# A change to a kernel

A Trainium2 kernel in Tile for eight cores. Each change is traced through the code before it is run; then its result is given, and at the end why.

## The inputs

From the reference program:

~~~python
kernel_name = 'mk_seq_preln_d1_jaxref_r4_7fe4c6'
~~~

The reference program's inputs, by name, type and shape, before any split over the cores:

~~~text
L0_attn_x: bfloat16 [2, 4096, 256]
L0_attn_ln1_g: bfloat16 [256]
L0_attn_ln1_b: bfloat16 [256]
L0_attn_wq: bfloat16 [256, 256]
L0_attn_wk: bfloat16 [256, 256]
L0_attn_wv: bfloat16 [256, 256]
L0_attn_wo: bfloat16 [256, 256]
L0_attn_ln2_g: bfloat16 [256]
L0_attn_ln2_b: bfloat16 [256]
L0_attn_w1: bfloat16 [256, 1024]
L0_attn_w2: bfloat16 [1024, 256]
L0_ffn_CB: bfloat16 [256, 256]
L0_ffn_SCB: bfloat16 [256]
L0_ffn_bias: bfloat16 [256]
~~~

## The kernel

This version passes the check below.

~~~python
import ml_dtypes
import numpy as np
from concourse import bass, mybir
from concourse.libnrt import ArmIdentity
from concourse.replica_groups import get_dma_mask_from_physical
BF = mybir.dt.bfloat16
F32 = mybir.dt.float32
I8 = mybir.dt.int8
AF = mybir.ActivationFunctionType
OP = mybir.AluOpType
ET = mybir.EngineType
EPS = 1e-5
def input_shard_spec():
    return {"L0_attn_x": ("core_a", ("core_b", "hbm"), None)}
def _target(arm, rank):
    base = arm.logical - arm.logical % 8
    for k in range(128):
        a = ArmIdentity(k, n=128)
        if a.logical == base + rank:
            return a.pa
    raise AssertionError
def _consts():
    ident = np.eye(128, dtype=np.float32)
    p = np.arange(128)
    blk = (p[:, None] // 16 == p[None, :] // 16).astype(np.float32)
    hm = np.zeros((128, 2, 16), np.float32)
    for c in range(2):
        hm[p, c, c * 8 + p // 16] = 1.0
    cen = np.concatenate([ident - 1.0 / 256.0, np.full((128, 128), -1.0 / 256.0, np.float32)], axis=1)
    row = (p[:, None] == 0) * np.ones((1, 128), np.float32)
    return np.concatenate([ident, blk, hm.reshape(128, -1), row, cen], axis=1).astype(ml_dtypes.bfloat16)
def _sel():
    sel = np.zeros((64, 4, 2, 128), np.float32)
    for t in range(4):
        for c in range(2):
            for d in range(128):
                sel[t * 16 + c * 8 + d // 16, t, c, d] = 1.0
    return sel.reshape(64, -1).astype(ml_dtypes.bfloat16)
def kernel(tc, ins, outs):
    nc = tc.nc
    x = ins["L0_attn_x"]
    out = outs[0]
    NT = 8
    CHUNKS = [(0, 1), (1, 2), (3, 2), (5, 2), (7, 1)]
    NCH = len(CHUNKS)
    table = nc.inline_tensor(_consts())
    seltab = nc.inline_tensor(_sel())
    with (
        tc.sbuf_pool(name="const", bufs=1) as cp,
        tc.sbuf_pool(name="act", bufs=1) as ap,
        tc.sbuf_pool(name="work", bufs=3) as wp,
        tc.psum_pool(name="ps", bufs=2) as pp,
    ):
        def mm_tile(shape, name, dt=F32):
            return pp.tile(shape, dt, name=name, tag="mm", bufs=3)
        def tp_tile(name):
            return pp.tile([128, 1024], BF, name=name, tag="tp", bufs=2)
        def ff_tile(shape, name):
            return pp.tile(shape, F32, name=name, tag="ff", bufs=3)
        kvmine = cp.tile([128, 132], F32, name="kvmine")
        kvall = cp.tile([128, 3, 132], F32, name="kvall")
        kvx = [kvmine[:, 0:128].bitcast(BF)] + [kvall[:, i, 0:128].bitcast(BF) for i in range(3)]
        recv = [cp.tile([128, 7, n, 256], BF, name=f"recv{i}") for i, (t0, n) in enumerate(CHUNKS)]
        xt = ap.tile([128, NT, 256], BF, name="xt")
        xv = x[0].rearrange("(p t) d -> p t d", p=128)
        cb = cp.tile([128, 672], BF, name="cbf")
        row1 = cb[:, 288:416]
        cen = cb[:, 416:672]
        sel = cp.tile([64, 1024], BF, name="sel")
        zsel = ap.tile([128, 2, 16], BF, name="zsel")
        hm = cb[:, 256:288].rearrange("p (c h) -> p c h", c=2)
        ident = cb[:, 0:128]
        blkm = cb[:, 128:256]
        vec = cp.tile([4, 128], BF, name="vec")
        vec2 = cp.tile([6, 128], BF, name="vec2")
        brow = cp.tile([128, 256], BF, name="brow")
        ones = cp.tile([128, 512], BF, name="ones")
        mhalf = cp.tile([128, 16], F32, name="mhalf")
        cst = cp.tile([128, 4], F32, name="cst")
        cols = cp.tile([128, 4], F32, name="cols")
        b1b = cp.tile([128, 2], BF, name="b1b")
        g2b = cp.tile([128, 4], F32, name="g2b")
        scbs = cp.tile([128, 2], F32, name="scbs")
        mv = ap.tile([128, NT, 2], F32, name="mv1")
        lg = ap.tile([128, NT], F32, name="lg")
        r01 = ap.tile([128, NT], F32, name="r01")
        tw = ap.tile([128, NT], F32, name="tw")
        rr = ap.tile([128, NT], F32, name="rr")
        shift = ap.tile([128, NT], F32, name="shift")
        n1 = ap.tile([128, NT, 256], BF, name="n1")
        uT = ap.tile([128, 2, 1024], BF, name="uT")
        phk = ap.tile([128, NT, 256], BF, name="phk")
        phq = ap.tile([128, 2, 1024], BF, name="phq")
        phn = ap.tile([128, 2, 1024], BF, name="phn")
        Gs = ap.tile([128, 2, 256], BF, name="Gs")
        bv = cp.tile([128, 2], F32, name="bv")
        Bm = cp.tile([128, 2, 128], BF, name="Bm")
        Qs = cp.tile([128, 2, 256], F32, name="Qs")
        cws = cp.tile([128, 2, 256], BF, name="cws")
        cm_ = cp.tile([128, 2], F32, name="cm_")
        cT = cp.tile([128, 2, 256], BF, name="cT")
        zall = ap.tile([128, 2], F32, name="zall")
        z2 = ap.tile([128, 2], F32, name="z2")
        zblk = ap.tile([128, 2, 128], BF, name="zblk")
        Ps = ap.tile([128, 2, 256], BF, name="Ps")
        def loadw(name, kc, n, eng):
            t = cp.tile([128, kc, n], BF, name="w_" + name)
            eng.dma_start(out=t[:], in_=ins[name][:].rearrange("(c p) n -> p c n", p=128))
            return t
        def loadv(v, i, name):
            nc.gpsimd.dma_start(out=v[2 * i:2 * i + 2, :], in_=ins[name][:].rearrange("(c d) -> c d", c=2))
        def stats1(c):
            stats(xt[:, 2 * c:2 * c + 2, :], mv[:, 2 * c:2 * c + 2, :], 2)
        def lnexp(c):
            s = slice(2 * c, 2 * c + 2)
            nc.scalar.activation(lg[:, s], mv[:, s, 1], AF.Ln, bias=cst[:, 0:1], scale=1.0 + EPS)
            nc.scalar.activation(r01[:, s], lg[:, s], AF.Exp, scale=-0.5)
        def norm1(c):
            for t in (2 * c, 2 * c + 1):
                nc.vector.tensor_scalar(n1[:, t, :], xt[:, t, :], mv[:, t, 0:1], r01[:, t:t + 1], op0=OP.subtract, op1=OP.mult)
        tps = {}
        kps = {}
        eks = {}
        def trans1(c):
            tp = tp_tile("tp")
            tps[c] = tp[:, 0:512].rearrange("p (h n) -> p h n", h=2)
            for i in range(2):
                for h in range(2):
                    nc.tensor.transpose(tps[c][:, h, 128 * i:128 * i + 128], n1[:, 2 * c + i, 128 * h:128 * h + 128], ident)
        def evac1(c):
            for h in range(2):
                if h == 1:
                    nc.vector.tensor_scalar(uT[:, h, 256 * c:256 * c + 256], tps[c][:, h, :], cols[:, h:h + 1], cols[:, 2 + h:3 + h], op0=OP.mult, op1=OP.add)
                else:
                    nc.scalar.activation(uT[:, h, 256 * c:256 * c + 256], tps[c][:, h, :], AF.Identity, bias=cols[:, 2 + h:3 + h], scale=cols[:, h:h + 1])
        def kmm1(c):
            kps[c] = mm_tile([128, 2, 256], "kp")
        def kmm(c):
            kp = kps[c]
            for i in range(2):
                nc.tensor.matmul(kp[:, i, :], row1, ones[:, 0:256], start=True, stop=False)
                for h in range(2):
                    nc.tensor.matmul(kp[:, i, :], uT[:, h, 256 * c + 128 * i:256 * c + 128 * i + 128], wk[:, h, :], start=False, stop=(h == 1))
        def kexp(c):
            eks[c] = wp.tile([128, 2, 256], BF, name="ek")
            nc.scalar.activation(eks[c][:], kps[c][:], AF.Exp, bias=cst[:, 2:3])
        def kphi(c):
            nc.vector.scalar_tensor_tensor(phk[:, 2 * c:2 * c + 2, :], kps[c][:], 1.0, eks[c][:], op0=OP.max, op1=OP.min)
        def gmm(c):
            for t in (2 * c, 2 * c + 1):
                for h in range(2):
                    nc.tensor.matmul(G[h][:], n1[:, t, 128 * h:128 * h + 128], phk[:, t, :], start=(t == 0), stop=(t == NT - 1))
        qps, eqs = {}, {}
        def qmm(n, m):
            qp = mm_tile([128, 512], "qp")
            qps[n, m] = qp
            nc.tensor.matmul(qp[:], row1, ones[:, 0:512], start=True, stop=False)
            for h in range(2):
                nc.tensor.matmul(qp[:], wq[:, h, 128 * m:128 * m + 128], uT[:, h, 512 * n:512 * n + 512], start=False, stop=(h == 1))
        def qexp(n, m):
            eqs[n, m] = wp.tile([128, 512], BF, name="eq")
            nc.scalar.activation(eqs[n, m][:], qps[n, m][:], AF.Exp, bias=cst[:, 2:3])
        def qphi(n, m):
            nc.vector.scalar_tensor_tensor(phq[:, m, 512 * n:512 * n + 512], qps[n, m][:], 1.0, eqs[n, m][:], op0=OP.max, op1=OP.min)
        dps, rds = {}, {}
        def warm(dst, k):
            for _ in range(k):
                nc.tensor.matmul(dst, ones[:, 0:128], ones[:, 0:dst.shape[1]], start=True, stop=True)
        def den0(k):
            t0, n = CHUNKS[k]
            dps[k] = ff_tile([128, 2, 128 * n], "dp")
            for c in range(2):
                nc.tensor.matmul(dps[k][:, c, :], zblk[:, c, :], phq[:, c, 128 * t0:128 * (t0 + n)], start=True, stop=True)
        def den0act(k):
            n = CHUNKS[k][1]
            ld = wp.tile([128, 2, 128 * n], F32, name=f"ld{n}")
            nc.scalar.activation(ld[:], dps[k][:], AF.Ln, bias=cst[:, 1:2])
            rds[k] = ap.tile([128, 2, 128 * n], BF, name=f"rd{k}")
            nc.scalar.activation(rds[k][:], ld[:], AF.Exp, scale=-1.0)
        dht, rTs = {}, {}
        def denh(j):
            dht[j] = ff_tile([128, 4, 16], "dh")
            for i in range(4):
                t = 4 * j + i
                for c in range(2):
                    nc.tensor.matmul(dht[j][:, i, :], phq[:, c, 128 * t:128 * t + 128], zsel[:, c, :], start=(c == 0), stop=(c == 1))
        def denhact(j):
            ld = wp.tile([128, 64], F32, name="ldh")
            nc.scalar.activation(ld[:], dht[j][:].rearrange("p a b -> p (a b)"), AF.Ln, bias=cst[:, 1:2])
            dht[j] = wp.tile([128, 64], BF, name="rdh")
            nc.scalar.activation(dht[j][:], ld[:], AF.Exp, scale=-1.0)
        def denht(j):
            tp = tp_tile("tph")
            nc.tensor.transpose(tp[0:64, 0:128], dht[j][:], ident)
            rTs[j] = ap.tile([64, 128], BF, name=f"rT{j}")
            nc.vector.tensor_copy(rTs[j][:], tp[0:64, 0:128])
        def denb(k):
            t0, n = CHUNKS[k]
            rds[k] = ff_tile([128, 2, 128 * n], "db")
            for c in range(2):
                for i in range(n):
                    j, u = divmod(t0 + i, 4)
                    nc.tensor.matmul(rds[k][:, c, 128 * i:128 * i + 128], sel[:, 256 * u + 128 * c:256 * u + 128 * c + 128], rTs[j][:], start=True, stop=True)
        def denmul(k):
            t0, n = CHUNKS[k]
            ts = slice(128 * t0, 128 * (t0 + n))
            nc.vector.tensor_tensor(phn[:, :, ts], phq[:, :, ts], rds[k][:], op=OP.mult)
        S = [dict() for _ in range(NCH)]
        def stats(src, dst, n):
            st = [wp.tile([128, 6], F32, name=f"st{i}") for i in range(n)]
            for i in range(n):
                nc.vector.bn_stats(st[i][:], src[:, i, :])
            for i in range(n):
                nc.vector.bn_aggr(dst[:, i, :], st[i][:])
        def rstd(mv_t, n):
            e = wp.tile([128, n], F32, name=f"e{n}")
            r = wp.tile([128, n], F32, name=f"r{n}")
            nc.gpsimd.tensor_scalar(e[:], mv_t[:, :, 1], EPS, None, op0=OP.add)
            nc.gpsimd.tensor_tensor(r[:], e[:], mhalf[:, 0:n], op=OP.pow)
            return r
        def yalloc(c):
            S[c]["yp"] = mm_tile([128, CHUNKS[c][1], 256], "yp")
        def ymm(c):
            t0, n = CHUNKS[c]
            if "yp" not in S[c]:
                yalloc(c)
            yp = S[c]["yp"]
            for i in range(n):
                t = t0 + i
                for h in range(2):
                    nc.tensor.matmul(yp[:, i, :], phn[:, h, 128 * t:128 * t + 128], Ps[:, h, :], start=(h == 0), stop=(h == 1))
        def x2i(c, i):
            t0, n = CHUNKS[c]
            if i == 0:
                S[c]["x2"] = wp.tile([128, n, 256], BF, name=f"x2_{n}")
                S[c]["m2"] = wp.tile([128, n, 2], F32, name=f"m2_{n}")
            t = t0 + i
            nc.vector.scalar_tensor_tensor(S[c]["x2"][:, i, :], xt[:, t, :], rr[:, t:t + 1], S[c]["yp"][:, i, :], op0=OP.mult, op1=OP.add)
        def x2(c):
            t0, n = CHUNKS[c]
            for i in range(n):
                x2i(c, i)
            stats(S[c]["x2"], S[c]["m2"], n)
        def rstd_act(c):
            n = CHUNKS[c][1]
            e = wp.tile([128, n], F32, name=f"e{n}")
            S[c]["r2"] = r = wp.tile([128, n], F32, name=f"r{n}")
            nc.scalar.activation(e[:], S[c]["m2"][:, :, 1], AF.Ln, bias=cst[:, 3:4])
            nc.scalar.activation(r[:], e[:], AF.Exp, scale=-0.5)
        def pool2(c):
            t0, n = CHUNKS[c]
            if "r2" not in S[c]:
                S[c]["r2"] = rstd(S[c]["m2"], n)
            S[c]["sx"] = sx = wp.tile([128, n, 256], BF, name=f"sx_{n}")
            nc.gpsimd.tensor_tensor(sx[:], S[c]["x2"][:], xt[:, t0:t0 + n, :], op=OP.add)
        def norm2(c):
            t0, n = CHUNKS[c]
            S[c]["n2"] = n2 = wp.tile([128, n, 256], BF, name=f"n2_{n}")
            for i in range(n):
                nc.vector.tensor_scalar(n2[:, i, :], S[c]["x2"][:, i, :], S[c]["m2"][:, i, 0:1], S[c]["r2"][:, i:i + 1], op0=OP.subtract, op1=OP.mult)
        def transn(c, key):
            t0, n = CHUNKS[c]
            tp = tp_tile("tpn")
            v = tp[:, 0:256 * n].rearrange("p (h n) -> p h n", h=2)
            S[c]["tp" + key] = v
            for i in range(n):
                for h in range(2):
                    nc.tensor.transpose(v[:, h, 128 * i:128 * i + 128], S[c][key][:, i, 128 * h:128 * h + 128], ident)
        def evach(c):
            t0, n = CHUNKS[c]
            S[c]["hT"] = hT = wp.tile([128, 2, 128 * n], BF, name=f"hT_{n}")
            for h in range(2):
                if c == 0:
                    nc.vector.tensor_scalar(hT[:, h, :], S[c]["tpn2"][:, h, :], g2b[:, h:h + 1], g2b[:, 2 + h:3 + h], op0=OP.mult, op1=OP.add)
                else:
                    nc.scalar.activation(hT[:, h, :], S[c]["tpn2"][:, h, :], AF.Identity, bias=g2b[:, 2 + h:3 + h], scale=g2b[:, h:h + 1])
        def groups(c):
            return 2 * CHUNKS[c][1]
        def ff1(c, g):
            t0, n = CHUNKS[c]
            per = 4 // n
            hT = S[c]["hT"]
            if ("fp", g) not in S[c]:
                S[c]["fp", g] = ff_tile([128, per, 128 * n], "fp")
            fp = S[c]["fp", g]
            for j in range(per):
                f = g * per + j
                for h in range(2):
                    nc.tensor.matmul(fp[:, j, :], w1[:, h, 128 * f:128 * f + 128], hT[:, h, :], start=(h == 0), stop=(h == 1))
        def quant(c, g):
            t0, n = CHUNKS[c]
            per = 4 // n
            if g % 2 == 0:
                S[c]["qi"] = wp.tile([128, 2 * per, 128 * n], I8, name=f"qi_{n}")
            u = g % 2
            nc.vector.tensor_scalar(S[c]["qi"][:, u * per:u * per + per, :], S[c]["fp", g][:], 127.0, -128.0, op0=OP.min, op1=OP.max)
        def gelu(c, g2):
            t0, n = CHUNKS[c]
            per = 4 // n
            if g2 == 0:
                S[c]["ge"] = wp.tile([128, 8, 128 * n], BF, name=f"ge_{n}", bufs=2)
            nc.scalar.activation(S[c]["ge"][:, 2 * g2 * per:2 * (g2 + 1) * per, :], S[c]["qi"][:], AF.Gelu_apprx_tanh, scale=0.1)
        def ff2(c):
            t0, n = CHUNKS[c]
            S[c]["x4p"] = x4p = mm_tile([128, n, 256], "x4p")
            ge = S[c]["ge"]
            for i in range(n):
                nc.tensor.matmul(x4p[:, i, :], ident, S[c]["sx"][:, i, :], start=True, stop=False)
                for f in range(8):
                    nc.tensor.matmul(x4p[:, i, :], ge[:, f, 128 * i:128 * i + 128], w2[:, f, :], start=False, stop=(f == 7))
        def evac4(c):
            t0, n = CHUNKS[c]
            S[c]["x4"] = wp.tile([128, n, 256], BF, name=f"x4_{n}")
            for i in range(n):
                nc.scalar.activation(S[c]["x4"][:, i, :], S[c]["x4p"][:, i, :], AF.Identity, bias=shift[:, t0 + i:t0 + i + 1])
        def stats4(c):
            t0, n = CHUNKS[c]
            S[c]["m3"] = m3 = wp.tile([128, n, 2], F32, name=f"m3_{n}")
            stats(S[c]["x4"], m3, n)
        def pool4(c):
            n = CHUNKS[c][1]
            S[c]["r3"] = rstd(S[c]["m3"], n)
            t0 = CHUNKS[c][0]
            S[c]["x4b"] = wp.tile([128, n, 256], F32, name=f"x4b_{n}")
            nc.gpsimd.tensor_tensor(S[c]["x4b"][:], S[c]["x4"][:], brow[:].unsqueeze(1).to_broadcast([128, n, 256]), op=OP.add)
        def evaca(c):
            t0, n = CHUNKS[c]
            S[c]["aT"] = aT = wp.tile([128, 2, 128 * n], BF, name=f"aT_{n}")
            nc.scalar.copy(aT[:], S[c]["tpx4"])
        def cbmm(c):
            t0, n = CHUNKS[c]
            S[c]["op"] = op_ = mm_tile([128, n, 256], "op_")
            for i in range(n):
                for h in range(2):
                    nc.tensor.matmul(op_[:, i, :], S[c]["aT"][:, h, 128 * i:128 * i + 128], cT[:, h, :], start=(h == 0), stop=(h == 1))
        def evaco(c):
            t0, n = CHUNKS[c]
            S[c]["ot"] = ot = wp.tile([128, n, 256], BF, name=f"ot_{n}")
            for i in range(n):
                nc.vector.scalar_tensor_tensor(ot[:, i, :], S[c]["op"][:, i, :], S[c]["r3"][:, i:i + 1], S[c]["x4b"][:, i, :], op0=OP.mult, op1=OP.add)
        ov = out[:].rearrange("b s d -> (b s) d").rearrange("(r p t) d -> p r t d", r=8, p=128)
        def send(cc, c):
            t0, n = CHUNKS[c]
            ts = slice(t0, t0 + n)
            ot = S[c]["ot"]
            for arm in tc.SwitchCoreId([ET.Pool, ET.SP], n=128):
                rank = arm.logical % 8
                if rank == 0:
                    cc.wait_inc(cc.sems[1 + c], 3 * 16 + 4 * 8, acquire=[recv[c][:]])
                    nc.sync.dma_start(out=ov[:, 1:8, ts, :], in_=recv[c][:])
                else:
                    pa = _target(arm, 0)
                    cc.remote_dma(recv[c][:, rank - 1, :, :], ot[:], remote_sem=cc.sems[1 + c], pid=pa.pnc, routing_id=pa.rid,
                                  dma_engine_mask=get_dma_mask_from_physical(arm.pa.phys, pa.phys))
        with tc.manual_schedule():
            for i in range(2):
                nc.sync.dma_start(out=xt[:, 2 * i:2 * i + 2, :], in_=xv[:, 2 * i:2 * i + 2, :])
            nc.gpsimd.dma_start(out=cb[:], in_=table[:])
            nc.scalar.preload_act_table_set("natural_log_exp_and_others")
            for i, n in enumerate(("L0_attn_ln1_g", "L0_attn_ln1_b")):
                nc.scalar.dma_start(out=vec[2 * i:2 * i + 2, :], in_=ins[n][:].rearrange("(c d) -> c d", c=2))
            wk = loadw("L0_attn_wk", 2, 256, nc.scalar)
            for i in range(2, 4):
                nc.sync.dma_start(out=xt[:, 2 * i:2 * i + 2, :], in_=xv[:, 2 * i:2 * i + 2, :])
            for i, n in enumerate(("L0_attn_ln2_g", "L0_attn_ln2_b", "L0_ffn_SCB")):
                loadv(vec2, i, n)
            nc.gpsimd.dma_start(out=brow[:], in_=ins["L0_ffn_bias"][:].unsqueeze(0).to_broadcast([128, 256]))
            wv = loadw("L0_attn_wv", 2, 256, nc.sync)
            wq = loadw("L0_attn_wq", 2, 256, nc.sync)
            wo = loadw("L0_attn_wo", 2, 256, nc.sync)
            cw = loadw("L0_ffn_CB", 2, 256, nc.sync)
            nc.sync.dma_start(out=sel[:], in_=seltab[:])
            w1 = loadw("L0_attn_w1", 2, 1024, nc.sync)
            w2 = loadw("L0_attn_w2", 8, 256, nc.sync)
            gwv = cp.tile([128, 2, 256], BF, name="gwv")
            nc.vector.memset(cst[:, 0:1], EPS * EPS)
            nc.vector.memset(cst[:, 1:2], 1e-6)
            nc.vector.memset(cst[:, 2:3], -1.0)
            nc.vector.memset(ones[:], 1.0)
            nc.vector.memset(mhalf[:], -0.5)
            wps = mm_tile([128, 512], "wps")
            for _ in range(9):
                nc.tensor.matmul(wps[:], ones[:, 0:128], ones[:], start=True, stop=True)
            nc.vector.memset(cst[:, 3:4], EPS)
            stats1(0)
            lnexp(0)
            vps = ff_tile([128, 512], "vps").bitcast(BF)
            nc.tensor.transpose(vps[:, 0:4], vec[:], ident[0:4, 0:4])
            stats1(1)
            nc.vector.tensor_copy(cols[:], vps[:, 0:4])
            norm1(0)
            lnexp(1)
            trans1(0)
            nc.vector.tensor_copy(b1b[:], cols[:, 2:4])
            stats1(2)
            evac1(0)
            for c in range(2):
                nc.gpsimd.tensor_scalar(gwv[:, c, :], wv[:, c, :], cols[:, c:c + 1], None, op0=OP.mult)
            norm1(1)
            trans1(1)
            kmm1(0)
            warm(kps[0][:, 0, :], 8)
            kmm(0)
            lnexp(2)
            stats1(3)
            evac1(1)
            kexp(0)
            norm1(2)
            trans1(2)
            kmm1(1)
            warm(kps[1][:, 0, :], 4)
            kmm(1)
            lnexp(3)
            evac1(2)
            kexp(1)
            norm1(3)
            trans1(3)
            G = [ff_tile([128, 256], "G0"), ff_tile([128, 256], "G1")]
            kphi(0)
            kmm1(2)
            kmm(2)
            evac1(3)
            gmm(0)
            kexp(2)
            kphi(1)
            kmm1(3)
            kmm(3)
            kexp(3)
            gmm(1)
            kphi(2)
            gmm(2)
            qmm(0, 0)
            kphi(3)
            gmm(3)
            zp = ff_tile([128, 2], "zp")
            for h in range(2):
                for t in range(NT):
                    nc.tensor.matmul(zp[:, h:h + 1], phk[:, t, 128 * h:128 * h + 128], ones[:, 0:1], start=(t == 0), stop=(t == NT - 1))
            nc.vector.tensor_copy(Gs[:, 0, :], G[0][:])
            nc.scalar.copy(Gs[:, 1, :], G[1][:])
            nc.vector.tensor_copy(kvmine[:, 128:130], zp[:])
            kvp = mm_tile([128, 2, 128], "kvp")
            for c in range(2):
                for h in range(2):
                    nc.tensor.matmul(kvp[:, c, :], gwv[:, h, 128 * c:128 * c + 128], Gs[:, h, 128 * c:128 * c + 128], start=(h == 0), stop=(h == 1))
            for c in range(2):
                nc.vector.tensor_tensor(kvx[0][:, 128 * c:128 * c + 128], kvp[:, c, :], blkm, op=OP.mult)
            qmm(0, 1)
            qexp(0, 0)
            qexp(0, 1)
            nc.gpsimd.tensor_scalar(tw[:], mv[:, :, 1], EPS, None, op0=OP.add)
            nc.gpsimd.tensor_tensor(rr[:], tw[:], mhalf[:, 0:NT], op=OP.pow)
        cm = tc.collective(
            replica_groups=[list(range(8))],
            shared_outs=[kvall[:]] + [t[:] for t in recv],
            sems=1 + NCH,
        )
        with cm as cc:
            for arm in tc.SwitchCoreId([ET.Pool], n=128):
                rank = arm.logical % 8
                dsts = []
                for d in (1, 2, 3):
                    pa = _target(arm, rank ^ d)
                    dsts.append(bass.Dst(kvall[:, d - 1, 0:130], rid=pa.rid, pnc=pa.pnc, write_sem=cc.sems[0].sem))
                cc.remote_dma_fused([bass.RemoteDMATransfer(dma_engine_mask=0xFFFF, srcs=[kvmine[:, 0:130]], dsts=dsts)])
            cc.wait_inc(cc.sems[0], 48, acquire=[kvall[:]])
            with tc.manual_schedule():
                qmm(1, 0)
                qexp(1, 0)
                qphi(0, 0)
                bvp = ff_tile([128, 512], "bvp")
                for m in range(2):
                    for h in range(2):
                        nc.tensor.matmul(bvp[:, m:m + 1], wv[:, h, 128 * m:128 * m + 128], b1b[:, h:h + 1], start=(h == 0), stop=(h == 1))
                vps2 = bvp.bitcast(BF)
                nc.tensor.transpose(vps2[:, 128:134], vec2[:], ident[0:6, 0:6])
                nc.vector.tensor_copy(bv[:], bvp[:, 0:2])
                nc.vector.tensor_scalar(g2b[:], vps2[:, 128:132], 10.0, None, op0=OP.mult)
                nc.vector.tensor_scalar(scbs[:], vps2[:, 132:134], 1.0 / 127.0, None, op0=OP.mult)
                for c in range(2):
                    nc.vector.tensor_scalar(Bm[:, c, :], blkm, bv[:, c:c + 1], None, op0=OP.mult)
                qphi(0, 1)
                qmm(1, 1)
                qexp(1, 1)
                Qp = ff_tile([128, 2, 256], "Qp")
                for c in range(2):
                    nc.tensor.matmul(Qp[:, c, :], Bm[:, c, :], wo[:, c, :], start=True, stop=True)
                nc.scalar.copy(Qs[:], Qp[:])
                for c in range(2):
                    nc.gpsimd.tensor_scalar(cws[:, c, :], cw[:, c, :], scbs[:, c:c + 1], None, op0=OP.mult)
                nc.vector.tensor_reduce(z2[:], kvall[:, :, 128:130].rearrange("p r c -> p c r"), op=OP.add, axis=mybir.AxisListType.X)
                nc.vector.tensor_tensor(zall[:], kvmine[:, 128:130], z2[:], op=OP.add)
                for c in range(2):
                    nc.vector.tensor_scalar(zblk[:, c, :], blkm, zall[:, c:c + 1], None, op0=OP.mult)
                for c in range(2):
                    nc.vector.tensor_scalar(zsel[:, c, :], hm[:, c, :], zall[:, c:c + 1], None, op0=OP.mult)
                Pp = [ff_tile([128, 256], f"Pp{c}") for c in range(2)]
                def pmm(c):
                    for r in range(4):
                        nc.tensor.matmul(Pp[c][:], kvx[r][:, 128 * c:128 * c + 128], wo[:, c, :], start=(r == 0), stop=(r == 3))
                pmm(0)
                den0(0)
                den0act(0)
                pmm(1)
                den0(1)
                den0act(1)
                denh(0)
                denhact(0)
                for c in range(2):
                    nc.vector.scalar_tensor_tensor(Ps[:, c, :], Qs[:, c, :], zall[:, c:c + 1], Pp[c][:], op0=OP.mult, op1=OP.add)
                denmul(0)
                yalloc(0)
                warm(S[0]["yp"][:, 0, :], 3)
                ymm(0)
                qphi(1, 0)
                x2(0)
                denmul(1)
                rstd_act(0)
                pool2(0)
                yalloc(1)
                warm(S[1]["yp"][:, 0, :], 6)
                ymm(1)
                qphi(1, 1)
                denh(1)
                denhact(1)
                nc.scalar.preload_act_table_set("gelu_apprx_tanh_and_others")
                norm2(0)
                transn(0, "n2")
                x2i(1, 0)
                evach(0)
                x2i(1, 1)
                ff1(0, 0)
                ff1(0, 1)
                denht(0)
                denht(1)
                quant(0, 0)
                stats(S[1]["x2"], S[1]["m2"], 2)
                pool2(1)
                quant(0, 1)
                gelu(0, 0)
                nc.vector.scalar_tensor_tensor(shift[:], mv[:, :, 0], -1.0, rr[:], op0=OP.mult, op1=OP.mult)
                denb(2)
                denmul(2)
                norm2(1)
                transn(1, "n2")
                evach(1)
                denb(3)
                denmul(3)
                denb(4)
                denmul(4)
            for c in range(1, NCH + 2):
                a, b, d = c + 1, c - 1, c - 2
                A, M, B, D = a < NCH, c < NCH, 0 <= b < NCH, 0 <= d < NCH
                with tc.manual_schedule():
                    if A:
                        ymm(a)
                        x2(a)
                        pool2(a)
                    half = groups(c) // 2 if M else 0
                    if M:
                        for g in range(half):
                            ff1(c, g)
                        for g in range(half):
                            quant(c, g)
                            if g % 2:
                                gelu(c, g // 2)
                    if D:
                        cbmm(d)
                        evaco(d)
                        nc.scalar.dma_start(out=ov[:, 0, CHUNKS[d][0]:CHUNKS[d][0] + CHUNKS[d][1], :], in_=S[d]["ot"][:])
                    if A:
                        norm2(a)
                    if c == 1:
                        cps = tp_tile("cps")[:, 0:512].rearrange("p (h n) -> p h n", h=2)
                        for h in range(2):
                            for k in range(2):
                                nc.tensor.transpose(cps[:, h, 128 * k:128 * k + 128], cws[:, k, 128 * h:128 * h + 128], ident)
                        cTr = cp.tile([128, 2, 256], BF, name="cTr")
                        nc.scalar.copy(cTr[:], cps)
                    if B:
                        ff2(b)
                        evac4(b)
                    if A:
                        transn(a, "n2")
                    if c == 1:
                        cTp = mm_tile([128, 2, 256], "cTp")
                        for h in range(2):
                            nc.tensor.matmul(cTp[:, h, :], cen[:, 0:128], cTr[:, h, :], start=True, stop=False)
                            nc.tensor.matmul(cTp[:, h, :], cen[:, 128:256], cTr[:, 1 - h, :], start=False, stop=True)
                        nc.scalar.copy(cT[:], cTp[:])
                    if B:
                        stats4(b)
                        pool4(b)
                    if A:
                        evach(a)
                    if M:
                        for g in range(half, groups(c)):
                            ff1(c, g)
                    if B:
                        transn(b, "x4")
                        evaca(b)
                    if M:
                        for g in range(half, groups(c)):
                            quant(c, g)
                            if g % 2:
                                gelu(c, g // 2)
                if D:
                    send(cc, d)
~~~

## The check

Each version is built for the chip and then run in the instruction-level simulator with its race detector on. The run must end, and the outputs must be finite and agree with the reference within bounds. A version can fail by a data race, a semaphore race, a deadlock, NaN or inf, wrong values, a read of memory that it has not written, or a refusal by the build. The simulator fills memory that was never written with NaN and refuses most reads of bytes that still belong to an earlier tile. Tile gives a tile its slot at its first write; tiles of one tag take their slots in the order in which the code first writes them, while other ready work may be reordered; a deadlock over slots is found when the kernel is built.

## Change 1, to the kernel above

~~~diff
--- before.py
+++ after.py
@@ -102,6 +102,7 @@
         zall = ap.tile([128, 2], F32, name="zall")
         z2 = ap.tile([128, 2], F32, name="z2")
         zblk = ap.tile([128, 2, 128], BF, name="zblk")
+        zmb = ap.tile([128, 2, 128], BF, name="zmb")
         Ps = ap.tile([128, 2, 256], BF, name="Ps")
         def loadw(name, kc, n, eng):
             t = cp.tile([128, kc, n], BF, name="w_" + name)
@@ -133,14 +134,15 @@
                     nc.vector.tensor_scalar(uT[:, h, 256 * c:256 * c + 256], tps[c][:, h, :], cols[:, h:h + 1], cols[:, 2 + h:3 + h], op0=OP.mult, op1=OP.add)
                 else:
                     nc.scalar.activation(uT[:, h, 256 * c:256 * c + 256], tps[c][:, h, :], AF.Identity, bias=cols[:, 2 + h:3 + h], scale=cols[:, h:h + 1])
-        def kmm1(c):
+        def kmm1(c, w):
             kps[c] = mm_tile([128, 2, 256], "kp")
+            warm(kps[c][:, 0, :], w)
+            nc.tensor.matmul(kps[c][:].rearrange("p a b -> p (a b)"), row1, ones[:], start=True, stop=False)
         def kmm(c):
             kp = kps[c]
             for i in range(2):
-                nc.tensor.matmul(kp[:, i, :], row1, ones[:, 0:256], start=True, stop=False)
-                for h in range(2):
-                    nc.tensor.matmul(kp[:, i, :], uT[:, h, 256 * c + 128 * i:256 * c + 128 * i + 128], wk[:, h, :], start=False, stop=(h == 1))
+                for h in range(2):
+                    nc.tensor.matmul(kp[:, i, :], uT[:, h, 256 * c + 128 * i:256 * c + 128 * i + 128], wk[:, h, :], start=False, stop=(i == 1 and h == 1))
         def kexp(c):
             eks[c] = wp.tile([128, 2, 256], BF, name="ek")
             nc.scalar.activation(eks[c][:], kps[c][:], AF.Exp, bias=cst[:, 2:3])
@@ -355,11 +357,11 @@
         with tc.manual_schedule():
             for i in range(2):
                 nc.sync.dma_start(out=xt[:, 2 * i:2 * i + 2, :], in_=xv[:, 2 * i:2 * i + 2, :])
-            nc.gpsimd.dma_start(out=cb[:], in_=table[:])
-            nc.scalar.preload_act_table_set("natural_log_exp_and_others")
             for i, n in enumerate(("L0_attn_ln1_g", "L0_attn_ln1_b")):
                 nc.scalar.dma_start(out=vec[2 * i:2 * i + 2, :], in_=ins[n][:].rearrange("(c d) -> c d", c=2))
-            wk = loadw("L0_attn_wk", 2, 256, nc.scalar)
+            nc.scalar.preload_act_table_set("natural_log_exp_and_others")
+            nc.sync.dma_start(out=cb[:], in_=table[:])
+            wk = loadw("L0_attn_wk", 2, 256, nc.gpsimd)
             for i in range(2, 4):
                 nc.sync.dma_start(out=xt[:, 2 * i:2 * i + 2, :], in_=xv[:, 2 * i:2 * i + 2, :])
             for i, n in enumerate(("L0_attn_ln2_g", "L0_attn_ln2_b", "L0_ffn_SCB")):
@@ -369,7 +371,6 @@
             wq = loadw("L0_attn_wq", 2, 256, nc.sync)
             wo = loadw("L0_attn_wo", 2, 256, nc.sync)
             cw = loadw("L0_ffn_CB", 2, 256, nc.sync)
-            nc.sync.dma_start(out=sel[:], in_=seltab[:])
             w1 = loadw("L0_attn_w1", 2, 1024, nc.sync)
             w2 = loadw("L0_attn_w2", 8, 256, nc.sync)
             gwv = cp.tile([128, 2, 256], BF, name="gwv")
@@ -379,7 +380,7 @@
             nc.vector.memset(ones[:], 1.0)
             nc.vector.memset(mhalf[:], -0.5)
             wps = mm_tile([128, 512], "wps")
-            for _ in range(9):
+            for _ in range(8):
                 nc.tensor.matmul(wps[:], ones[:, 0:128], ones[:], start=True, stop=True)
             nc.vector.memset(cst[:, 3:4], EPS)
             stats1(0)
@@ -387,67 +388,65 @@
             vps = ff_tile([128, 512], "vps").bitcast(BF)
             nc.tensor.transpose(vps[:, 0:4], vec[:], ident[0:4, 0:4])
             stats1(1)
+            norm1(0)
             nc.vector.tensor_copy(cols[:], vps[:, 0:4])
-            norm1(0)
             lnexp(1)
             trans1(0)
-            nc.vector.tensor_copy(b1b[:], cols[:, 2:4])
+            kmm1(0, 6)
             stats1(2)
             evac1(0)
+            nc.gpsimd.tensor_copy(b1b[:], cols[:, 2:4])
             for c in range(2):
                 nc.gpsimd.tensor_scalar(gwv[:, c, :], wv[:, c, :], cols[:, c:c + 1], None, op0=OP.mult)
+            lnexp(2)
             norm1(1)
+            kmm(0)
             trans1(1)
-            kmm1(0)
-            warm(kps[0][:, 0, :], 8)
-            kmm(0)
-            lnexp(2)
+            kexp(0)
             stats1(3)
             evac1(1)
-            kexp(0)
+            lnexp(3)
+            kmm1(1, 4)
+            kmm(1)
             norm1(2)
             trans1(2)
-            kmm1(1)
-            warm(kps[1][:, 0, :], 4)
-            kmm(1)
-            lnexp(3)
-            evac1(2)
             kexp(1)
             norm1(3)
             trans1(3)
-            G = [ff_tile([128, 256], "G0"), ff_tile([128, 256], "G1")]
+            evac1(2)
             kphi(0)
-            kmm1(2)
+            kmm1(2, 0)
             kmm(2)
             evac1(3)
+            kexp(2)
+            G = [ff_tile([128, 256], "G0"), ff_tile([128, 256], "G1")]
             gmm(0)
-            kexp(2)
             kphi(1)
-            kmm1(3)
+            kmm1(3, 0)
             kmm(3)
             kexp(3)
             gmm(1)
             kphi(2)
+            zp = ff_tile([128, 2], "zp")
+            def zmm(t0, t1):
+                for t in range(t0, t1):
+                    for h in range(2):
+                        nc.tensor.matmul(zp[:, h:h + 1], phk[:, t, 128 * h:128 * h + 128], ones[:, 0:1], start=(t == 0 and h == 0), stop=(t == NT - 1 and h == 1))
             gmm(2)
-            qmm(0, 0)
+            zmm(0, 6)
             kphi(3)
             gmm(3)
-            zp = ff_tile([128, 2], "zp")
-            for h in range(2):
-                for t in range(NT):
-                    nc.tensor.matmul(zp[:, h:h + 1], phk[:, t, 128 * h:128 * h + 128], ones[:, 0:1], start=(t == 0), stop=(t == NT - 1))
+            zmm(6, 8)
             nc.vector.tensor_copy(Gs[:, 0, :], G[0][:])
             nc.scalar.copy(Gs[:, 1, :], G[1][:])
             nc.vector.tensor_copy(kvmine[:, 128:130], zp[:])
             kvp = mm_tile([128, 2, 128], "kvp")
+            warm(kvp[:, 0, :], 3)
             for c in range(2):
                 for h in range(2):
                     nc.tensor.matmul(kvp[:, c, :], gwv[:, h, 128 * c:128 * c + 128], Gs[:, h, 128 * c:128 * c + 128], start=(h == 0), stop=(h == 1))
             for c in range(2):
                 nc.vector.tensor_tensor(kvx[0][:, 128 * c:128 * c + 128], kvp[:, c, :], blkm, op=OP.mult)
-            qmm(0, 1)
-            qexp(0, 0)
-            qexp(0, 1)
             nc.gpsimd.tensor_scalar(tw[:], mv[:, :, 1], EPS, None, op0=OP.add)
             nc.gpsimd.tensor_tensor(rr[:], tw[:], mhalf[:, 0:NT], op=OP.pow)
         cm = tc.collective(
@@ -465,35 +464,39 @@
                 cc.remote_dma_fused([bass.RemoteDMATransfer(dma_engine_mask=0xFFFF, srcs=[kvmine[:, 0:130]], dsts=dsts)])
             cc.wait_inc(cc.sems[0], 48, acquire=[kvall[:]])
             with tc.manual_schedule():
-                qmm(1, 0)
-                qexp(1, 0)
-                qphi(0, 0)
+                qmm(0, 0)
+                qexp(0, 0)
+                qmm(0, 1)
+                qexp(0, 1)
                 bvp = ff_tile([128, 512], "bvp")
                 for m in range(2):
                     for h in range(2):
                         nc.tensor.matmul(bvp[:, m:m + 1], wv[:, h, 128 * m:128 * m + 128], b1b[:, h:h + 1], start=(h == 0), stop=(h == 1))
                 vps2 = bvp.bitcast(BF)
                 nc.tensor.transpose(vps2[:, 128:134], vec2[:], ident[0:6, 0:6])
+                for c in range(2):
+                    nc.vector.tensor_scalar(zmb[:, c, :], blkm, kvmine[:, 128 + c:129 + c], None, op0=OP.mult)
                 nc.vector.tensor_copy(bv[:], bvp[:, 0:2])
+                for c in range(2):
+                    nc.vector.tensor_scalar(Bm[:, c, :], blkm, bv[:, c:c + 1], None, op0=OP.mult)
+                qphi(0, 0)
+                Qp = ff_tile([128, 2, 256], "Qp")
+                for c in range(2):
+                    nc.tensor.matmul(Qp[:, c, :], Bm[:, c, :], wo[:, c, :], start=True, stop=True)
+                qmm(1, 0)
+                nc.scalar.copy(Qs[:], Qp[:])
+                qexp(1, 0)
+                qphi(0, 1)
                 nc.vector.tensor_scalar(g2b[:], vps2[:, 128:132], 10.0, None, op0=OP.mult)
                 nc.vector.tensor_scalar(scbs[:], vps2[:, 132:134], 1.0 / 127.0, None, op0=OP.mult)
                 for c in range(2):
-                    nc.vector.tensor_scalar(Bm[:, c, :], blkm, bv[:, c:c + 1], None, op0=OP.mult)
-                qphi(0, 1)
+                    nc.gpsimd.tensor_scalar(cws[:, c, :], cw[:, c, :], scbs[:, c:c + 1], None, op0=OP.mult)
                 qmm(1, 1)
                 qexp(1, 1)
-                Qp = ff_tile([128, 2, 256], "Qp")
+                nc.vector.tensor_reduce(z2[:], kvall[:, :, 128:130].rearrange("p r c -> p c r"), op=OP.add, axis=mybir.AxisListType.X)
                 for c in range(2):
-                    nc.tensor.matmul(Qp[:, c, :], Bm[:, c, :], wo[:, c, :], start=True, stop=True)
-                nc.scalar.copy(Qs[:], Qp[:])
-                for c in range(2):
-                    nc.gpsimd.tensor_scalar(cws[:, c, :], cw[:, c, :], scbs[:, c:c + 1], None, op0=OP.mult)
-                nc.vector.tensor_reduce(z2[:], kvall[:, :, 128:130].rearrange("p r c -> p c r"), op=OP.add, axis=mybir.AxisListType.X)
+                    nc.vector.scalar_tensor_tensor(zblk[:, c, :], blkm, z2[:, c:c + 1], zmb[:, c, :], op0=OP.mult, op1=OP.add)
                 nc.vector.tensor_tensor(zall[:], kvmine[:, 128:130], z2[:], op=OP.add)
-                for c in range(2):
-                    nc.vector.tensor_scalar(zblk[:, c, :], blkm, zall[:, c:c + 1], None, op0=OP.mult)
-                for c in range(2):
-                    nc.vector.tensor_scalar(zsel[:, c, :], hm[:, c, :], zall[:, c:c + 1], None, op0=OP.mult)
                 Pp = [ff_tile([128, 256], f"Pp{c}") for c in range(2)]
                 def pmm(c):
                     for r in range(4):
@@ -504,49 +507,46 @@
                 pmm(1)
                 den0(1)
                 den0act(1)
-                denh(0)
-                denhact(0)
                 for c in range(2):
                     nc.vector.scalar_tensor_tensor(Ps[:, c, :], Qs[:, c, :], zall[:, c:c + 1], Pp[c][:], op0=OP.mult, op1=OP.add)
                 denmul(0)
                 yalloc(0)
-                warm(S[0]["yp"][:, 0, :], 3)
+                warm(S[0]["yp"][:, 0, :], 2)
                 ymm(0)
-                qphi(1, 0)
                 x2(0)
-                denmul(1)
                 rstd_act(0)
                 pool2(0)
+                qphi(1, 0)
+                denmul(1)
                 yalloc(1)
-                warm(S[1]["yp"][:, 0, :], 6)
+                warm(S[1]["yp"][:, 0, :], 2)
                 ymm(1)
-                qphi(1, 1)
-                denh(1)
-                denhact(1)
-                nc.scalar.preload_act_table_set("gelu_apprx_tanh_and_others")
                 norm2(0)
                 transn(0, "n2")
+                qphi(1, 1)
+                den0(2)
+                den0act(2)
+                evach(0)
                 x2i(1, 0)
-                evach(0)
-                x2i(1, 1)
                 ff1(0, 0)
                 ff1(0, 1)
-                denht(0)
-                denht(1)
+                den0(3)
+                den0act(3)
+                den0(4)
+                den0act(4)
+                nc.scalar.preload_act_table_set("gelu_apprx_tanh_and_others")
+                x2i(1, 1)
                 quant(0, 0)
                 stats(S[1]["x2"], S[1]["m2"], 2)
                 pool2(1)
                 quant(0, 1)
                 gelu(0, 0)
                 nc.vector.scalar_tensor_tensor(shift[:], mv[:, :, 0], -1.0, rr[:], op0=OP.mult, op1=OP.mult)
-                denb(2)
                 denmul(2)
                 norm2(1)
                 transn(1, "n2")
                 evach(1)
-                denb(3)
                 denmul(3)
-                denb(4)
                 denmul(4)
             for c in range(1, NCH + 2):
                 a, b, d = c + 1, c - 1, c - 2
~~~

### Trace

1. Hunks in order.
 - Adds SBUF tile `zmb` [128,2,128] BF.
 - `kmm1(c, w)` now allocates `kp` (tag "mm"), warms it, and issues one 512-column `row1` matmul with `start=True`. `kmm` only accumulates, with one `stop`.
 - The `cb` load moves to sync, the `wk` load to gpsimd, and the table preload after the `vec` loads.
 - The `sel` load is removed.
 - Warm count goes from 9 to 8.
 - The first block is reordered. `b1b` moves to gpsimd. `zmm` splits the `zp` sums with one start and one stop. `kvp` is warmed. The q work leaves this block.
 - In the collective block all four `qmm` run, `zmb` is built from `kvmine`, `zblk` becomes a fused op, and `zsel` is no longer written.
 - In the tail, `denh`/`denht`/`denb` calls go. `den0`/`den0act` for chunks 2, 3 and 4 come in, and the gelu preload comes later.

2. `kmm1`/`kmm`: does the single start lose either half? `kp` is [128,2,256] F32, 2048 bytes per partition, one bank. The warm matmuls write columns 0-255 with start and stop. The `row1` matmul then clears the bank's bits and writes 1 in all 512 columns. `kmm` adds two products to columns 0-255 (i=0), then two to 256-511 (i=1), all with `start=False`. The Trainium skill's PSUM page states that such a matmul adds where the bit is set, and that `last_mm` acts as 0x0. Every column receives 1 + k, as before. N=512 is one bank, which is legal.

3. `zmm`: does column 1 accumulate onto stale data? `zp` takes an "ff" slot after `vps`, G0 and G1. At t=0, h=0 the start clears the bits of the whole bank and writes column 0. At t=0, h=1 column 1's bit is clear, so it overwrites and sets the bit. From t=1 to t=7 both columns add, and no other start touches this bank; the `gmm` starts are in the banks of G0 and G1. `zmm(0,6)` reads `phk` 0-5, written by `kphi(0..2)`; `zmm(6,8)` follows `kphi(3)`. The sums are whole before the copy to `kvmine[:,128:130]`.

4. First block, "mm" slots with bufs=3: `wps` 0, kp0 1, kp1 2, kp2 0, kp3 1, kvp 2. kp3 needs `kexp(0)` and `kphi(0)`; both are emitted before `kmm1(3, 0)`. kvp needs `kphi(1)`, also earlier. Its warm writes 128 columns and the real c=0,h=0 start overwrites them.
 "tp" with bufs=2: `trans1(2)` needs `evac1(0)` and `trans1(3)` needs `evac1(1)`, both emitted earlier. `evac1(2)` now follows `trans1(3)`, which does not need its slot. `kmm(2)` comes after `evac1(2)`.
 No cycle on ScalarE: `kexp(0)` precedes `evac1(1)`, but `kmm(0)` and `trans1(1)` need neither in the wrong direction.

5. Are the moved reads fed? `norm1(0)` before the `cols` copy uses only `xt`, `mv` and `r01`. `evac1(0)`, `b1b` and `gwv` follow `cols`. `lnexp(2)` follows `stats1(2)`, and `lnexp(3)` follows `stats1(3)`, before `norm1(3)`. `row1` and `ident` come from `cb`, still loaded whole. `b1b` on gpsimd is SBUF to SBUF, legal there. `wk` keeps its dtype; either queue can carry a plain load.

6. Collective block, "mm": qp00 slot 0, qp01 slot 1, qp10 slot 2 (after kvp's two masks), qp11 slot 0 after `qphi(0, 0)`, emitted earlier. `yalloc(0)` needs qp01's `qphi(0, 1)`; `yalloc(1)` can take yp0's slot after `x2(0)`, emitted earlier. "eq" with bufs=3: eq11 needs `qphi(0, 0)`, emitted before. All of them close in order.

7. `zblk`: own part plus the peers'. `zmb` is blkm·`kvmine` column 128+c, read after its write in the first block and only read by the remote send. `z2` follows the acquire of `kvall`. blkm·z2 + zmb equals blkm·zall up to an extra bf16 rounding of one of four summands, about 2^-9 relative, in a denominator that is rounded to bf16 anyway. `Ps` still uses `zall`, computed before it. Operands are all SBUF at partition 0.

8. "ff" order in the block: bvp, Qp, Pp0, dp0, Pp1, dp1, dp2, fp00, fp01, dp3, dp4. bvp is now held until `g2b`/`scbs`, which precede dp0 on VectorE and depend only on bvp. dp1 can use dp0's slot after `den0act(0)`, or wait for Pp0's read in `Ps`, which does not depend on dp1. At fp01 the three live tiles are dp2, fp00 and fp01. dp3 gets dp2's slot after `den0act(2)`. Could dp4 lock up? It may take dp3's slot after `den0act(3)`. Were it to take fp00's instead, `quant(0, 0)` needs only ff1(0,0) and the earlier `x2i(1, 1)`, whose `ymm(1)` is earlier on TensorE. Neither branch returns to `den0(4)`.

9. Do the den0 reads have data? Chunk 2 is `t0=3, n=2`, columns 384-639 of `phq`, crossing the n=0/1 halves; it needs all four `qphi`, and `qphi(1, 1)` precedes `den0(2)`. Chunk 3 is 640-895, chunk 4 is 896-1023. dp is at most 2·256·4 = 2048 bytes, one bank; two complete groups in halves, each single-matmul, so the second start loses nothing. `denmul(2..4)` reads `rds[k]` from tiles `rd2`..`rd4`, written by `den0act`; no `denb` overwrites them.

10. Activation tables: `den0act(2..4)` use Ln and Exp, all before the gelu preload. `rstd_act(0)` too. Afterwards ScalarE runs `gelu`, Identity and copies; `pool2(1)` uses gpsimd pow since "r2" is absent. No return to Ln.

11. Removed writers: `sel` and `zsel` are never written now. Their readers are `denb` and `denh`, and no call to either remains, so no unwritten read follows. `rT` likewise. Space: about 3 KiB added, and `rT`/`ldh`/`rdh` drop out; growth is small.

12. Tail order: `norm2(0)` follows `pool2(0)`; `evach(0)` follows `transn(0, "n2")` and `g2b`; `x2i(1, 0)` follows `ymm(1)`; `stats` follows `x2i(1, 1)`. The later loop finds phn of chunks 2-4 from `denmul(2..4)`, as its `ymm(a)` needs. The semaphores of the collective and `send` are untouched.

13. Weighing: the riskiest new access is column 1 of `zp` starting without its own start flag, closed by `start=(t == 0 and h == 0)` clearing the same bank first. The tight slot is dp4, closed by the earlier `den0act(3)`. No fault follows from the steps; the forecast is a pass, with a small remainder for slot handling and for the unused tiles.

Verdict before the run: it passes the check (chance of passing: 85 in 100).

### Result

The version passed the check.

## Why change 1 passed

A near version read memory that it had not written, or went out of bounds:

~~~text
concourse.bass_interp.WorkerFailure: Worker process crashed during simulation: 1 (exit code 1), 2 (exit code 1), 3 (exit code 1), 4 (exit code 1)
Worker 1 raised RuntimeError: Attempt to read data for sbuf tensor phq_138 (id: 34) accessed memory that's partially uninitialized
(The other workers' errors are in this exception's `raised`, and on stderr.)
~~~

From that version to this one:

~~~diff
--- before.py
+++ after.py
@@ -514,5 +514,4 @@
                 warm(S[0]["yp"][:, 0, :], 2)
                 ymm(0)
-                den0(2)
                 x2(0)
                 rstd_act(0)
@@ -520,5 +519,4 @@
                 qphi(1, 0)
                 denmul(1)
-                den0act(2)
                 yalloc(1)
                 warm(S[1]["yp"][:, 0, :], 2)
@@ -527,4 +525,6 @@
                 transn(0, "n2")
                 qphi(1, 1)
+                den0(2)
+                den0act(2)
                 evach(0)
                 x2i(1, 0)
~~~

It holds because every column of `phq` that `den0(2)` reads is written before it. `CHUNKS[2]` is (3, 2), so the read `phq[:, c, 128 * t0:128 * (t0 + n)]` covers columns 384 to 639 for c = 0 and 1. `qphi(n, m)` writes `phq[:, m, 512 * n:512 * n + 512]`, so the read needs all four calls: columns 384-511 from `qphi(0, 0)` and `qphi(0, 1)`, columns 512-639 from `qphi(1, 0)` and `qphi(1, 1)`. Here `den0(2)` stands directly after `qphi(1, 1)`.

In the near version `den0(2)` stood after `ymm(0)`, ahead of `qphi(1, 0)` and `qphi(1, 1)`. Tile takes dependencies from the accesses already traced, so a read traced before its writer gets no wait for it. The message names `phq_138` as "partially uninitialized", which fits 128 of the 256 columns being unwritten for each c. It does not name the instruction, but `den0(2)` is the only reader of `phq` that the two versions place differently; `den0act(2)`, the other moved call, reads `dps[2]`.

The deciding rule, that a read of unwritten bytes is refused, comes from the message; the missing write comes from the code. The removed writers, those of `sel` and `zsel`, do no harm, because no `denb` or `denh` call remains to read them.

On a chip. No chip run of this version is shown, and a pass in the simulator leaves that open.

The trace in hindsight. The forecast was right. Step 9 decided it: it found that chunk 2 "crossing the n=0/1 halves" "needs all four `qphi`" and that `qphi(1, 1)` precedes `den0(2)`, exactly what the near version broke.

Step 7 holds: "read after its write in the first block" is said of `kvmine` column 128+c, which the first block writes, and `Ps` uses `zall`, "computed before it".

Step 8's slot claim "dp4 … may take dp3's slot" left the slot choice open; the pass settles that the build found no slot deadlock. Step 13 ranked `zp` column 1 as riskiest, while the near version failed at `phq`.

To carry over. When a reader that spans several producer blocks is moved, compute its column range and check that each call writing part of that range is issued earlier in the code.
